# A change to a kernel

A Trainium2 kernel in raw Bass. Each change is traced through the code before it is run; then its result is given, and at the end why.

## The inputs

The reference program's inputs, by name, type and shape:

~~~text
x: float32 [3125, 128]
src: int32 [100000]
dst: int32 [100000]
L0_gnn_W1: float32 [128, 256]
L0_gnn_b1: float32 [256]
L0_gnn_W2: float32 [256, 128]
L0_gnn_b2: float32 [128]
L1_gnn_W1: float32 [128, 16]
L1_gnn_b1: float32 [16]
L1_gnn_W2: float32 [16, 128]
L1_gnn_b2: float32 [128]
L2_gnn_W: float32 [128, 128]
L2_gnn_att_src: float32 [4, 32]
L2_gnn_att_dst: float32 [4, 32]
L2_gnn_bias: float32 [128]
L2_gnn_W_res: float32 [128, 128]
L2_gnn_bn_gamma: float32 [128]
L2_gnn_bn_beta: float32 [128]
L2_gnn_bn_mean: float32 [128]
L2_gnn_bn_var: float32 [128]
L3_gnn_Wn: float32 [128, 128]
L3_gnn_bn: float32 [128]
L3_gnn_WQ: float32 [4, 128, 128]
L3_gnn_bQ: float32 [4, 128]
L3_gnn_WK: float32 [4, 128, 128]
L3_gnn_bK: float32 [4, 128]
L3_gnn_WV: float32 [4, 128, 128]
L3_gnn_bV: float32 [4, 128]
L3_gnn_WO: float32 [4, 128, 128]
L3_gnn_bO: float32 [4, 128]
L3_gnn_ln_g: float32 [4, 128]
L3_gnn_ln_b: float32 [4, 128]
L3_gnn_Wout: float32 [128, 128]
L3_gnn_bout: float32 [128]
~~~

## The kernel

This version passes the check below. Parts that the changes do not touch are left out, as marked.

~~~python
from contextlib import ExitStack
import numpy as np
import concourse.bass as bass
from concourse import mybir
FP32, BF16, FP16, I32 = mybir.dt.float32, mybir.dt.bfloat16, mybir.dt.float16, mybir.dt.int32
FP32R = mybir.dt.float32r
ALU = mybir.AluOpType
ACT = mybir.ActivationFunctionType
AX = mybir.AxisListType
N, E, D = 3125, 100000, 128
T = 125
NT = N // T
C4 = 4 * T
NC = (NT + 3) // 4
FULL = NT - 3 * NC
CHUNKS = [(T * (3 * c + min(c, FULL)), T * (3 * c + 3 + min(c + 1, FULL))) for c in range(NC)]
NO_EDGE = -1.0e30
TINY = 2.0 ** -60
EP = 128
SPAN = 12 * EP
ROWS = (E + SPAN - 1) // SPAN
NG = ROWS * SPAN // EP
LAST = E - (ROWS - 1) * SPAN
CELL, PAIRS = 25, N // 25
WIDTHS = (13, 12)
FIXED = 4
KPN = 2 * NG + FIXED
EXACT = 2048
HID = 16
D_PAD = 1000000
ROUND = 12582912.0
S_PAD = 100000000
class Marks:
    def __init__(self, sem):
        self.sem, self.n = sem, 0
    def inc(self, ins, by=1):
        ins.then_inc(self.sem, by)
        self.n += by
        return self.n
def chain(eng, marks, ins):
    eng.wait_ge(marks.sem, marks.inc(ins))
WIDE = T - T % 16
LANDED = 32
def load_rows(eng, out, in_, landed):
    eng.dma_start(out[0:WIDE], in_[0:WIDE]).then_inc(landed, 16)
# ... lines 46 to 51 left out
class Norm:
    def __init__(self, sem, name, stat, x, h, spare, relu=True, turn=0):
# ... lines 54 to 58 left out
    def scales(self, dve, m):
# ... lines 60 to 64 left out
        chain(dve, m, dve.tensor_tensor(half, half, half, ALU.mult))
        dve.tensor_scalar(mean, mean, 0.5, None, ALU.mult)
        chain(dve, m, dve.tensor_scalar(var, var, 1.0 / D, 1e-5, ALU.mult, ALU.add))
        dve.scalar_tensor_tensor(out=var, in0=half, scalar=0.25, in1=var, op0=ALU.mult, op1=ALU.add).then_inc(self.scales_ready, 1)
        dve.wait_ge(self.scalar_done, 1 + self.turn)
        chain(dve, m, dve.reciprocal(var, var))
        chain(dve, m, dve.scalar_tensor_tensor(out=shift, in0=mean, scalar=-1.0, in1=var, op0=ALU.mult, op1=ALU.mult))
# ... lines 72 to 76 left out
    def tile_by_act(self, act, t):
        return act.activation(self.h[:, t, :], self.x[:, t, :], ACT.Relu if self.relu else ACT.Identity,
                              bias=self.stat[:, 2, t:t + 1], scale=self.stat[:, 1, t:t + 1])
    def tile_by_dve(self, dve, t):
        return dve.tensor_scalar(self.h[:, t, :], self.x[:, t, :], self.stat[:, 0, t:t + 1], self.stat[:, 1, t:t + 1],
                                 ALU.subtract, ALU.mult)
# ... lines 83 to 103 left out
def prepare(nc, G):
    with ExitStack() as ctx:
        sb = lambda name, shape, dt=FP32: ctx.enter_context(nc.sbuf_tensor(name, shape, dt))
        ps = lambda name, shape, dt=FP32: ctx.enter_context(nc.psum_tensor(name, shape, dt))
        sem = lambda name: ctx.enter_context(nc.semaphore(name))
# ... lines 109 to 128 left out
        consts_ready = sem("consts_ready")
# ... lines 130 to 137 left out
        turned = sem("turned")
# ... lines 139 to 141 left out
        with nc.Block() as block:
            @block.sync
            def _(sp):
                full = (ROWS - 1) * SPAN
                sp.wait_ge(padded, 2)
                for here, name in ((d_i, "dst"), (s_i, "src")):
                    sp.dma_start(here[0:ROWS - 1, :], G[name][0:full].rearrange("(p n) -> p n", n=SPAN)).then_inc(edges_in, 16)
                    sp.dma_start(here[ROWS - 1:ROWS, 0:LAST], G[name][full:E].rearrange("(a n) -> a n", a=1)).then_inc(edges_in, 16)
# ... lines 150 to 160 left out
            def _(pool):
                pool.memset(d_i[:, :], D_PAD).then_inc(padded, 1)
                pool.memset(s_i[:, :], S_PAD).then_inc(padded, 1)
                pool.memset(ident[:, :], 0.0).then_inc(consts_ready, 1)
                pool.wait_ge(consts_ready, 1)
                pool.affine_select(out=ident[:, :], in_=ident[:, :], compare_op=ALU.not_equal, fill=1.0,
                                   base=0, pattern=[[-1, 128]], channel_multiplier=1).then_inc(consts_ready, 1)
                split = WIDTHS[0] * NT
                pool.iota(G["iota_key"][:, 0:split], [[1, NT], [NT, WIDTHS[0]]], base=0, channel_multiplier=0,
                          allow_small_or_imprecise_dtypes=True).then_inc(consts_ready, 1)
                pool.iota(G["iota_key"][:, split:], [[1, NT], [NT, WIDTHS[1]]], base=0, channel_multiplier=0,
                          allow_small_or_imprecise_dtypes=True).then_inc(consts_ready, 1)
                pool.iota(G["iota_t"][:, :], [[1, 128]], base=0, channel_multiplier=0,
                          allow_small_or_imprecise_dtypes=True).then_inc(consts_ready, 1)
                pool.iota(gidx[:, :], [[1, NG]], base=0, channel_multiplier=0,
                          allow_small_or_imprecise_dtypes=True).then_inc(consts_ready, 1)
                for k in range(4):
                    pool.iota(edge[k][:, :], [[0, 1]], base=bounds[k], channel_multiplier=CELL,
                              allow_small_or_imprecise_dtypes=True).then_inc(consts_ready, 1)
                pool.memset(G["tiny"][:, :], TINY).then_inc(consts_ready, 1)
                pool.memset(kp[:, NG:, :], -1.0).then_inc(consts_ready, 1)
                pool.memset(G["agg"][:, :], 0.0).then_inc(consts_ready, 1)
            @block.scalar
            def _(act):
                norm.scalar(act)
            @block.vector
            def _(dve):
                m = Marks(dve_done)
                dve.wait_ge(edges_in, 16 * 4)
                q12 = lambda t: t[:, :].rearrange("p (q n) -> p q n", q=12)
                chain(dve, m, dve.tensor_copy(d_f[:, :], d_i[:, :]))
                chain(dve, m, dve.tensor_reduce(gmm[:, 0, :], q12(d_f), AX.X, ALU.min))
                dve.tensor_reduce(gmm[:, 1, :], q12(d_f), AX.X, ALU.max).then_inc(mm_ready, 1)
                chain(dve, m, dve.tensor_copy(s_f[:, :], s_i[:, :]))
                chain(dve, m, dve.tensor_scalar(tile_f[:, :], s_f[:, :], 1.0 / T, 0.5 / T - 0.5, ALU.mult, ALU.add))
                chain(dve, m, dve.tensor_scalar(tile_f[:, :], tile_f[:, :], ROUND, None, ALU.add))
                chain(dve, m, dve.tensor_scalar(tile_f[:, :], tile_f[:, :], ROUND, None, ALU.subtract))
                chain(dve, m, dve.scalar_tensor_tensor(out=s_f[:, :], in0=tile_f[:, :], scalar=-float(T), in1=s_f[:, :],
                                                       op0=ALU.mult, op1=ALU.add))
                dve.scalar_tensor_tensor(out=d_f[:, :], in0=d_f[:, :], scalar=float(NT), in1=tile_f[:, :],
                                         op0=ALU.mult, op1=ALU.add).then_inc(keys_ready, 1)
                dve.wait_ge(consts_ready, 13)
                dve.wait_ge(mm_back, LANDED)
                for k, (low, high) in enumerate(((0, 1), (2, 3))):
                    chain(dve, m, dve.tensor_scalar(picked[0][:, :], rows[:, 1, :], edge[low][:, 0:1], 1000.0, ALU.is_lt, ALU.mult))
# ... lines 206 to 208 left out
                for k, (low, high) in enumerate(((0, 1), (2, 3))):
                    chain(dve, m, dve.tensor_scalar(picked[1][:, :], rows[:, 0, :], edge[high][:, 0:1], None, ALU.is_le))
                    chain(dve, m, dve.tensor_tensor(picked[1][:, :], picked[1][:, :], gidx[:, :], ALU.mult))
# ... lines 212 to 215 left out
                chain(dve, m, dve.tensor_scalar(tab[:, 2:3], tab[:, 2:3], float(FIXED + 1), None, ALU.max))
                dve.tensor_copy(tab_i[:, :], tab[:, :]).then_inc(tab_ready, 1)
                for k in range(4):
                    j, column = k // 2, k % 2
                    dve.wait_ge(turned, k + 1)
# ... lines 221 to 233 left out
                chain(dve, m, dve.tensor_scalar(groups[:, 0:1], groups[:, 0:1], float(EXACT // EP), float(NT - 1), ALU.is_gt, ALU.mult))
                dve.tensor_scalar(G["trips"][:, :], groups[:, 0:1], 1.0, None, ALU.add)
            @block.tensor
            def _(pe):
                pe.wait_ge(consts_ready, 2)
                pe.wait_ge(keys_ready, 1)
                for j in range(2):
                    for column, src in ((0, d_f), (1, s_f)):
# ... lines 242 to 245 left out
                        last.then_inc(turned, 1)
def build_counts(nc, G):
    SLOTS, RING, DIAGS = PAIRS // NT, 4, 5
# ... lines 249 to 260 left out
    with ExitStack() as ctx:
        sb = lambda name, shape, dt=FP32: ctx.enter_context(nc.sbuf_tensor(name, shape, dt))
        ps = lambda name, shape, dt=FP32: ctx.enter_context(nc.psum_tensor(name, shape, dt))
        sem = lambda name: ctx.enter_context(nc.semaphore(name))
        blk = [sb(f"blk{p}", [T, NT, T]) for p in range(2)]
        blk16 = G["pair16"]
        lnrow = [sb(f"lnrow{p}", [128, N]) for p in range(2)]
        crow = [sb(f"crow{p}", [T, N]) for p in range(3)]
        fixed = [sb(f"fixed{r}", [EP, 2, FIXED, 2]) for r in range(RING)]
        hot_key = [sb(f"hot_key{p}", [EP, FIXED, KEYS[0] + KEYS[1]], BF16) for p in range(2)]
        hot_place = [sb(f"hot_place{p}", [EP, 2, FIXED, 128], BF16) for p in range(2)]
        over_key = sb("over_key", [EP, KEYS[0] + KEYS[1]], BF16)
        over_place = sb("over_place", [EP, 2, 128], BF16)
        dtile = [sb(f"dtile{p}", [T, T]) for p in range(DIAGS)]
        deg_parts = sb("deg_parts", [T, NT, NC])
        win = [ps(f"win{k}", [T, 2, 512]) for k in range(2)]
        turn = [ps(f"turn{k}", [T, C4]) for k in range(2)]
        acc = [ps(f"acc{k}", [D, C4]) for k in range(2)]
        ranges, h, sums, ident, kp = G["ranges"], G["h"], G["agg"], G["ident"], G["kp"]
        fixed_in = [sem(f"fixed_in{r}") for r in range(RING)]
        hot_made = sem("hot_made")
        over_made = sem("over_made")
        over_used = sem("over_used")
        win_full = sem("win_full")
        win_read = sem("win_read")
        turn_ready = sem("turn_ready")
        crow_made = sem("crow_made")
        bank_read = sem("bank_read")
        bias_made = sem("bias_made")
        whole_out = sem("whole_out")
        whole_home = sem("whole_home")
        bias_out = [sem(f"bias_out{p}") for p in range(2)]
        cast_done = sem("cast_done")
        counts16_out = G["counts16_out"]
        part_filled = sem("part_filled")
        part_added = sem("part_added")
        diag_ready = sem("diag_ready")
        rows_cleared = sem("rows_cleared")
        pair_at = lambda s: (s // SLOTS, s % SLOTS)
        with nc.Block() as block:
            @block.sync
            def _(sp):
                low = [sp.alloc_register(f"fetch_low{k}") for k in range(2)]
                def fetch(s):
                    r = s % RING
                    if s >= RING:
                        sp.wait_ge(hot_made, 2 * (s - RING) + 2)
                    for k in range(2):
                        sp.reg_load(low[k], ranges[0:1, 3 * s + k:3 * s + k + 1])
                        at = sp.snap(low[k], min_val=0, max_val=NG)
                        sp.dma_start(fixed[r][:, k, :, :], kp[:, bass.ds(at, FIXED), :]).then_inc(fixed_in[r], 16)
                trips, landed = sp.alloc_register("whole_trips"), sp.alloc_register("whole_landed")
                sp.reg_load(trips, G["trips"][0:1, 0:1])
                sp.reg_mov(landed, 0)
                def counts_home(b):
                    sp.wait_ge(win_read, 2 * SLOTS * (b + 1))
                    with sp.Fori(0, sp.snap(trips, min_val=1, max_val=NT)) as j:
                        sp.dma_start(G["counts_dram"][bass.ds(j, 1), :, b * T:(b + 1) * T].rearrange("a s d -> s a d"),
                                     blk[b % 2][:, bass.ds(j, 1), :]).then_inc(whole_out, 16)
                        sp.reg_add(landed, landed, 16)
                def counts_landed():
                    sp.wait_ge(whole_out, sp.snap(landed, min_val=16, max_val=2 ** 24))
                    sp.sem_inc(whole_home, 1)
                def counts16_home(q):
                    sp.wait_ge(cast_done, SLOTS * min(2 * q + 2, NT))
                    sp.dma_start(G["counts16_dram"][q, :, :], blk16[q % 2][:, :, :].rearrange("p t d -> p (t d)")).then_inc(counts16_out[q % 2], 16)
                def bias_home(b):
                    sp.wait_ge(bias_made, b + 1)
                    sp.dma_start(G["bias_dram"][b, :, :], lnrow[b % 2][:, :]).then_inc(bias_out[b % 2], 16)
                for s in range(RING - 1):
                    fetch(s)
                for s in range(PAIRS + SLOTS):
                    b, k = pair_at(s)
                    if s + RING - 1 < PAIRS:
                        fetch(s + RING - 1)
                    if k == 0 and b >= 1:
                        counts_home(b - 1)
                    if k == 1 and b >= 2:
                        bias_home(b - 2)
                    if k == 3 and b >= 1:
                        counts_landed()
                    if k == 2 and b >= 3 and b % 2 == 1:
                        counts16_home((b - 3) // 2)
                    if s == RING:
                        G["load_dense_weights"](sp)
                counts16_home(NT // 2)
                bias_home(NT - 1)
# ... lines 348 to 350 left out
            def _(dve):
# ... lines 352 to 361 left out
                def hots(s):
# ... lines 363 to 366 left out
                    places(hot_place[p][:, :, :, :].rearrange("e k i n -> e (k i) n"),
                           twice(fixed[r][:, :, :, :].rearrange("e k i c -> e (k i) c")), 2 * FIXED)
                    for k in range(2):
                        keys = slice(KEY_AT[k], KEY_AT[k] + KEYS[k])
                        base = -float(NT * (CELL * s + k * WIDTHS[0]))
                        for i in range(FIXED):
                            last = dve.tensor_scalar(hot_key[p][:, i, keys], G["iota_key"][:, keys], fixed[r][:, k, i, 0:1], base,
                                                     ALU.subtract, ALU.is_equal)
                            if (k, i) in loads_at:
                                n, reg = loads_at[k, i]
                                dve.reg_load(reg, ranges[0:1, 3 * s + n:3 * s + n + 1])
                        last.then_inc(hot_made, 1)
                    with dve.Fori(FIXED, dve.snap(most, min_val=FIXED + 1, max_val=NG)) as j:
                        dve.wait_ge(over_used, dve.snap(turns, min_val=1, max_val=2 ** 24))
                        for k in range(2):
                            keys = slice(KEY_AT[k], KEY_AT[k] + KEYS[k])
                            base = -float(NT * (CELL * s + k * WIDTHS[0]))
                            at = bass.ds(dve.snap(low[k], min_val=0, max_val=NG) + j, 1)
                            places(over_place[:, k:k + 1, :], twice(kp[:, at, :]), 1)
                            last = dve.tensor_scalar(over_key[:, keys], G["iota_key"][:, keys], kp[:, at, 0:1].rearrange("e a c -> e (a c)"), base,
                                                     ALU.subtract, ALU.is_equal)
                        last.then_inc(over_made, 1)
                        dve.reg_add(turns, turns, 1)
                def masked(b):
                    here = lnrow[b % 2][0:T, :]
                    dve.wait_ge(bank_read, NC * (b + 1))
                    dve.scalar_tensor_tensor(out=here, in0=here, scalar=-NO_EDGE, in1=here, op0=ALU.mult, op1=ALU.min
                                             ).then_inc(bias_made, 1)
                hots(0)
                for s in range(PAIRS + SLOTS):
                    b, k = pair_at(s)
                    if s + 1 < PAIRS:
                        hots(s + 1)
                    if k == 0 and b >= 2:
                        masked(b - 2)
                    for q, c in sums_at(b, k):
                        a, z = CHUNKS[c]
                        dve.wait_ge(part_filled, NC * q + c + 1)
                        if q:
                            dve.wait_ge(part_added, NC * (q - 1) + c + 1)
                        dve.tensor_tensor(sums[:, a:z], sums[:, a:z], acc[(NC * q + c) % 2][:, 0:z - a], ALU.add).then_inc(part_added, 1)
                masked(NT - 1)
                dve.tensor_reduce(G["deg"][:, :], deg_parts[:, :, :], AX.X, ALU.add)
            @block.tensor
            def _(pe):
                most = pe.alloc_register("over_most")
                turns = pe.alloc_register("over_turns")
                pe.reg_mov(turns, 1)
                pe.sem_inc(over_used, 1)
                def count(s):
                    p = s % 2
                    if s >= 2:
                        pe.wait_ge(win_read, 2 * (s - 2) + 2)
                    for k in range(2):
                        keys = slice(KEY_AT[k], KEY_AT[k] + KEYS[k])
                        pe.wait_ge(hot_made, 2 * s + k + 1)
                        for i in range(FIXED - 1):
                            pe.matmul(win[p][:, k, 0:KEYS[k]], hot_place[p][:, k, i, 0:T], hot_key[p][:, i, keys], start=(i == 0), stop=False)
                    pe.reg_load(most, ranges[0:1, 3 * s + 2:3 * s + 3])
                    with pe.Fori(FIXED, pe.snap(most, min_val=FIXED + 1, max_val=NG)) as _:
                        pe.wait_ge(over_made, pe.snap(turns, min_val=1, max_val=2 ** 24))
# ... lines 428 to 432 left out
                    for k in range(2):
                        keys = slice(KEY_AT[k], KEY_AT[k] + KEYS[k])
                        pe.matmul(win[p][:, k, 0:KEYS[k]], hot_place[p][:, k, FIXED - 1, 0:T], hot_key[p][:, FIXED - 1, keys],
                                  start=False, stop=True).then_inc(win_full, 1)
                for s in range(PAIRS + SLOTS):
# ... lines 438 to 440 left out
                    if b >= 1:
                        if k == 0:
                            pe.wait_ge(win_read, 2 * SLOTS * b)
                        for c in TURN_AT[k]:
                            a, z = CHUNKS[c]
                            unit = NC * (b - 1) + c
                            if unit >= 2:
                                pe.wait_ge(bank_read, unit - 1)
# ... lines 449 to 468 left out
            def _(act):
                act.preload_act_table(ACT.Ln)
                act.wait_ge(rows_cleared, 4)
                for s in range(PAIRS + SLOTS):
# ... lines 473 to 478 left out
                            act.wait_ge(whole_home, b - 1)
                        for j in range(2):
                            first = CELL * k + j * WIDTHS[0]
                            act.wait_ge(win_full, 2 * s + j + 1)
                            act.activation(blk[b % 2][:, :, first:first + WIDTHS[j]],
                                           win[s % 2][:, j, 0:KEYS[j]].rearrange("s (t d) -> s t d", t=NT), ACT.Copy).then_inc(win_read, 1)
                    if b >= 1:
                        g = b - 1
                        for c in TURN_AT[k]:
                            a, z = CHUNKS[c]
                            unit = NC * g + c
                            if c == 0 and g >= 2:
                                act.wait_ge(bias_out[g % 2], 16 * (g // 2))
                            if c == 0 and g >= 3:
                                act.wait_ge(part_filled, NC * ((g - 3) // 2 + 1))
                            turned = turn[unit % 2][:, 0:z - a]
                            act.wait_ge(turn_ready, unit + 1)
                            act.activation(crow[g % 3][:, a:z], turned, ACT.Copy, accum_out=deg_parts[:, g, c:c + 1]).then_inc(crow_made, 1)
                            act.activation(lnrow[g % 2][0:T, a:z], turned, ACT.Ln, bias=G["tiny"][0:T, :], scale=2.0).then_inc(bank_read, 1)
                        q, half = g // 2, g % 2
                        if k == 0:
                            act.wait_ge(win_read, 2 * SLOTS * b)
                            if half == 0 and q >= 2:
                                act.wait_ge(counts16_out[q % 2], 16 * (q // 2))
                        part = slice(NT // SLOTS * k, NT // SLOTS * (k + 1))
                        act.activation(blk16[q % 2][0:T, part, half * T:(half + 1) * T], blk[g % 2][:, part, :], ACT.Copy, scale=0.5).then_inc(cast_done, 1)
            @block.gpsimd
            def _(pool):
                for n, rows in enumerate((lnrow[0][96:128, :], lnrow[1][96:128, :], blk16[0][96:128, :, :], blk16[1][96:128, :, :])):
                    if n:
                        pool.wait_ge(rows_cleared, n)
                    pool.memset(rows, 0.0).then_inc(rows_cleared, 1)
                for b in range(NT):
                    pool.wait_ge(win_read, 2 * SLOTS * (b + 1))
                    if b >= DIAGS:
                        before = b - DIAGS
                        c = next(k for k in range(NC) if before in tiles_of(k))
                        pool.wait_ge(part_filled, NC * (before // 2) + c + 1)
                    one = dtile[b % DIAGS][:, :]
                    pool.tensor_tensor(one, blk[b % 2][:, b, :], ident[0:T, 0:T], ALU.mult).then_inc(diag_ready, 1)
# ... lines 519 to 529 left out
        before = q - len(self.tiles)
# ... lines 531 to 571 left out
def act_columns(act, banks, name, out, rows=128, func=None, bias=None, scale=1.0):
    for c, (a, z) in enumerate(CHUNKS):
        bank = banks.full(act, name, c)
        if bias is None:
            last = act.activation(out[:, a:z], bank[0:rows, 0:z - a], func or ACT.Copy, scale=scale)
        else:
            last = act.activation(out[:, a:z], bank[0:rows, 0:z - a], func or ACT.Identity, bias=bias, scale=scale)
# ... lines 579 to 601 left out
def layers_0_1(nc, G):
# ... lines 603 to 606 left out
    with ExitStack() as ctx:
        sb = lambda name, shape, dt=FP32: ctx.enter_context(nc.sbuf_tensor(name, shape, dt))
        sem = lambda name: ctx.enter_context(nc.semaphore(name))
# ... lines 610 to 674 left out
        with ExitStack() as mlp:
# ... lines 676 to 685 left out
            with nc.Block() as block:
# ... lines 687 to 735 left out
                def _(act):
# ... lines 737 to 739 left out
                    for c, (a, z) in enumerate(CHUNKS):
                        for j in range(2):
                            bank = banks.full(act, f"hid{c}", j)
                            act.activation(hid[j][:, a:z], bank[:, 0:z - a], ACT.Relu, bias=b1[:, j:j + 1]).then_inc(banks.read["act"], 1)
# ... lines 744 to 757 left out
                def _(dve):
# ... lines 759 to 767 left out
                    chain(dve, m, dve.tensor_scalar(pick[:, :], pick[:, :], 2.0, None, ALU.mult))
                    dve.wait_ge(deg_root, 1)
                    chain(dve, m, dve.reciprocal(G["dinv"][:, :], G["dinv"][:, :]))
                    for c in range(NC + 1):
                        if c < NC:
                            ts = tiles_of(c)
                            bank = banks.full(dve, f"mlp{c}", 0)
                            here = x[:, ts[0]:ts[-1] + 1, :]
                            dve.tensor_tensor(here, here, rows_view(bank, c, D), ALU.add).then_inc(banks.read["dve"], 1)
# ... lines 777 to 786 left out
                    dve.tensor_tensor(u[:, :, :], bank[0:T, 0:NT * HID].rearrange("p (t d) -> p t d", d=HID),
                                      each(G["dinv"][:, :], everything, HID), ALU.mult).then_inc(banks.read["dve"], 1)
# ... lines 789 to 791 left out
        with ExitStack() as convs:
# ... lines 793 to 796 left out
            sum_ps = [convs.enter_context(nc.psum_tensor(f"conv_sum{c}", [128, 2 * TWO], FP32)) for c in range(NS)]
# ... lines 798 to 800 left out
            with nc.Block() as block:
# ... lines 802 to 868 left out
                def _(dve):
# ... lines 870 to 874 left out
                    def rest(r):
                        with dve.Fori(0, dve.snap(n, min_val=1, max_val=NT)) as j:
                            dve.wait_ge(whole_in, dve.snap(landed, min_val=1, max_val=2 ** 24))
                            dve.tensor_scalar(rounded[:, :], whole, 0.5, None, ALU.mult).then_inc(whole_cast, 1)
# ... lines 879 to 881 left out
                            dve.scalar_tensor_tensor(out=beyond[:, :], in0=whole, scalar=0.5, in1=rounded[:, :],
                                                     op0=ALU.mult, op1=ALU.subtract).then_inc(rest_made, 1)
# ... lines 884 to 886 left out
                    def propagated(r, e):
                        ts = tiles_in(ends[r][e])
                        here = conv[:, ts, :]
                        turned = sum_ps[ends[r][e]][0:T, 0:(ts.stop - ts.start) * HID].rearrange("p (t d) -> p t d", d=HID)
                        dve.wait_ge(rows_turned, NS * r + e + 1)
                        chain(dve, m, dve.tensor_tensor(here, turned, u[:, ts, :], ALU.add))
                        chain(dve, m, dve.tensor_tensor(here, here, each(dinv, ts, HID), ALU.mult))
                        return ts, here
                    rest(0)
                    for e in range(NS):
                        ts, here = propagated(0, e)
                        chain(dve, m, dve.tensor_tensor(here, here, every(cb1[:, :], ts, HID), ALU.add))
                        chain(dve, m, dve.tensor_scalar(here, here, 0.0, None, ALU.max))
                        chain(dve, m, dve.tensor_tensor(u[:, ts, :], here, each(dinv, ts, HID), ALU.mult))
                        last = in_pieces(dve, m, ts, 1, here)
# ... lines 902 to 908 left out
        with ExitStack() as soft:
# ... lines 910 to 913 left out
            with nc.Block() as block:
# ... lines 915 to 920 left out
                def _(act):
# ... lines 922 to 925 left out
                    act.activation(small[:, 1, :], small[:, 1, :], ACT.Ln).then_inc(soft_out, 1)
# ... lines 927 to 948 left out
def graph_attention(nc, G):
    HEADS, CH, SLOPE, EPS = 4, 32, 0.2, 1e-5
    LN2 = float(np.log(2.0))
    PIECES = ((0, 8), (8, 16), (16, 24), (24, 25))
    NP, RING, LAG = len(PIECES), 3, 2
    UNITS, SET = HEADS * NT, 4
    with ExitStack() as ctx:
        sem = lambda name: ctx.enter_context(nc.semaphore(name))
        sbo = lambda name, shape, dt=FP32: ctx.enter_context(nc.sbuf_tensor(name, shape, dt))
        x, h, ident = G["x"], G["h"], G["ident"]
        res = sbo("res", [T, NT, D])
        vals = G["h_mem"][:, 0:NT * D].rearrange("p (t h w) -> p t h w", t=NT, h=HEADS)
        a_own = sbo("a_own", [T, NT, 2 * HEADS])
        a_dst = sbo("a_dst", [T, NT, HEADS])
        own = sbo("own", [T, NT, HEADS])
        neg_own = sbo("neg_own", [T, NT, HEADS])
        neg = sbo("neg", [T, NT, HEADS])
        den = sbo("den", [T, NT, HEADS])
        sums = G["agg"][0:T, 0:NT * D].rearrange("p (t h w) -> p t h w", t=NT, h=HEADS)
        with ExitStack() as pre:
# ... lines 969 to 983 left out
            with nc.Block() as block:
# ... lines 985 to 1024 left out
                def _(dve):
# ... lines 1026 to 1032 left out
                    dve.tensor_scalar(line_of(1), src, SLOPE, None, ALU.mult).then_inc(lines_made, 1)
                    dve.wait_ge(lines_made, 1)
                    chain(dve, m, dve.tensor_scalar(a_dst[:, :, :], dst, 1.0 - SLOPE, None, ALU.mult))
                    chain(dve, m, dve.tensor_tensor(own[:, :, :], src, a_dst[:, :, :], ALU.add))
                    chain(dve, m, dve.scalar_tensor_tensor(out=own[:, :, :], in0=src, scalar=SLOPE, in1=own[:, :, :],
                                                           op0=ALU.mult, op1=ALU.max))
                    chain(dve, m, dve.tensor_scalar(own[:, :, :], own[:, :, :], LN2, None, ALU.add))
                    dve.tensor_scalar(neg_own[:, :, :], own[:, :, :], -1.0, None, ALU.mult)
# ... lines 1041 to 1045 left out
        with ExitStack() as loop:
            sb = lambda name, shape, dt=FP32: loop.enter_context(nc.sbuf_tensor(name, shape, dt))
            line = [sb(f"line{g}", [T, 2, N]) for g in range(2)]
            bias = [sb(f"bias{p}", [128, N]) for p in range(2)]
# ... lines 1050 to 1054 left out
            sum_ps = loop.enter_context(nc.psum_tensor("gsum", [T, SET, CH], FP32))
# ... lines 1056 to 1076 left out
            with nc.Block() as block:
                @block.sync
                def _(sp):
# ... lines 1080 to 1085 left out
                    def load_bias(i):
                        if i >= 2:
                            sp.wait_ge(max_done, after[(i - 2) // NT, (i - 2) % NT, 1])
                        sp.dma_start(bias[i % 2][:, :], G["bias_dram"][i % NT, :, :]).then_inc(bias_in[i % 2], 16)
# ... lines 1090 to 1101 left out
                def _(dve):
# ... lines 1103 to 1109 left out
                    def maximum(n):
# ... lines 1111 to 1114 left out
                        here = row[n % RING][:, :]
                        dve.tensor_tensor_reduce(out=here, in0=here, in1=bias[i % 2][0:T, :], scale=1.0, scalar=-3.0e38,
                                                 op0=ALU.add, op1=ALU.max, accum_out=top[n % 2][:, :]).then_inc(max_done, 1)
                        dve.wait_ge(max_done, n + 1)
                        dve.scalar_tensor_tensor(out=neg[:, b, k:k + 1], in0=top[n % 2][:, :], scalar=-1.0, in1=neg_own[:, b, k:k + 1],
                                                 op0=ALU.mult, op1=ALU.min).then_inc(neg_done, 1)
# ... lines 1121 to 1130 left out
                def _(act):
                    act.preload_act_table(ACT.Exp)
                    for n in range(UNITS + 2):
                        if n < UNITS:
                            half, b, g, k = unit(n)
                            act.wait_ge(neg_done, n + 1)
                            act.activation(row[n % RING][:, :], row[n % RING][:, :], ACT.Exp, bias=neg[:, b, k:k + 1],
# ... lines 1138 to 1153 left out
                        if n >= 2 and (n - 1) % SET == 0:
# ... lines 1155 to 1157 left out
                            while e < SET:
                                half, b, g, k = unit(SET * u + e)
                                wide = 2 if e + 1 < SET and unit(SET * u + e + 1) == (half, b, g + 1, k + 1) else 1
                                last = act.activation(sums[:, b, k:k + wide, :], sum_ps[:, e:e + wide, :], ACT.Copy)
# ... lines 1162 to 1206 left out
        with ExitStack() as post:
# ... lines 1208 to 1218 left out
            with nc.Block() as block:
                @block.sync
                def _(sp):
                    for k, name in enumerate(("bias", "bn_gamma", "bn_beta", "bn_mean", "bn_var")):
# ... lines 1223 to 1233 left out
                def _(dve):
# ... lines 1235 to 1243 left out
                    for k in range(HEADS):
                        chain(dve, m, dve.tensor_tensor(w4[:, :, k, :], vals[:, :, k, :],
                                                        own[:, :, k].unsqueeze(2).broadcast_to([T, NT, CH]), ALU.mult))
                        chain(dve, m, dve.tensor_tensor(w4[:, :, k, :], w4[:, :, k, :], sums[:, :, k, :], ALU.add))
                        chain(dve, m, dve.tensor_tensor(w4[:, :, k, :], w4[:, :, k, :],
                                                        total[:, :, k].unsqueeze(2).broadcast_to([T, NT, CH]), ALU.mult))
                    chain(dve, m, dve.tensor_tensor(work[:, :, :], work[:, :, :], res[:, :, :], ALU.add))
                    bias, gamma, beta, mean, root = (rows[:, k, :] for k in range(5))
                    dve.wait_ge(root_out, 1)
                    chain(dve, m, dve.tensor_tensor(bias, bias, mean, ALU.subtract))
                    chain(dve, m, dve.reciprocal(root, root))
                    chain(dve, m, dve.tensor_tensor(gamma, gamma, root, ALU.mult))
                    chain(dve, m, dve.tensor_tensor(bias, bias, gamma, ALU.mult))
                    chain(dve, m, dve.tensor_tensor(beta, beta, bias, ALU.add))
                    chain(dve, m, dve.tensor_tensor(work[:, :, :], work[:, :, :], every(1), ALU.mult))
# ... lines 1259 to 1265 left out
def transformer(nc, G):
# ... lines 1267 to 1274 left out
    with ExitStack() as ctx:
        sbo = lambda name, shape, dt=FP32: ctx.enter_context(nc.sbuf_tensor(name, shape, dt))
        x, h, ident, agg = G["x"], G["h"], G["ident"], G["agg"]
        cols = sbo("cols3", [128, N])
        q_mem = sbo("q_mem", [128, NT * D])
        q, work = q_mem[:, 0:N], q_mem[0:T, :].rearrange("p (t d) -> p t d", d=D)
        parts = sbo("parts3", [T, NT, 6])
        row = [x[:, :, :].rearrange("p t d -> p (t d)")[:, 0:N], agg[0:T, 0:N], *(sbo(f"arow{k}", [T, N])[:, :] for k in range(2))]
        wcol = [sbo(f"awcol{k}", [T, 2, 2 * HALF], FP32R) for k in range(W_BUFFERS)]
        den = sbo("den3", [T, NT])
        stat = sbo("stat3", [T, 4, NT])
        w = sbo("w3", [D, 4, D])
        bq = sbo("bq", [D, 2])
        affine = sbo("affine", [D, 2])
        rows = sbo("rows3", [T, 4, D])
        k_high = sbo("k_high", [D, N + 1], FP32R)
        k_low = sbo("k_low", [D, N + 1], FP32R)
        vals_high = sbo("vals_high", [T, NT, D], FP32R)
        vals_low = sbo("vals_low", [T, NT, D], FP32R)
        bias = [sbo(f"abias{p}", [128, N]) for p in range(2)]
# ... lines 1295 to 1307 left out
        with ExitStack() as pre:
# ... lines 1309 to 1314 left out
            with nc.Block() as block:
# ... lines 1316 to 1342 left out
                def _(act):
                    act_columns(act, banks, "h", q)
                    act.wait_ge(first_in, 16 * 3)
                    act_columns(act, banks, "cols", cols, bias=bn[:, :])
                @block.vector
                def _(dve):
                    dve.wait_ge(first_in, 16 * 3)
                    dve.tensor_tensor(x[:, :, :], x[:, :, :], bout[:, :].unsqueeze(1).broadcast_to([T, NT, D]), ALU.add).then_inc(x_made, 1)
                    for c in range(NC):
                        ts = tiles_of(c)
                        bank = banks.full(dve, "rows", c)
                        dve.tensor_copy(h[:, ts[0]:ts[-1] + 1, :], rows_view(bank, c, D)).then_inc(banks.read["dve"], 1)
        kept = {}
        def sem(name):
            if name not in kept:
                kept[name] = ctx.enter_context(nc.semaphore(f"l3_{name}"))
            return kept[name]
        ps = lambda name: ctx.enter_context(nc.psum_tensor(name, [128, 512], FP32))
        q_high = [sbo(f"q_high{p}", [D, T], FP32R) for p in range(2)]
        q_low = [sbo(f"q_low{p}", [D, T], FP32R) for p in range(2)]
        top = [sbo(f"atop{k}", [T, NC]) for k in range(4)]
        neg = [sbo(f"aneg{k}", [T, 1]) for k in range(4)]
        expsum = [sbo(f"expsum{k}", [T, 2, NC]) for k in range(2)]
        message = [sbo(f"message{p}", [D, 2 * T]) for p in range(2)]
        s_ps = [ps(f"scores{k}") for k in range(S_BANKS)]
        turned_ps = [ps(f"aturned{k}") for k in range(T_BANKS)]
        sum_ps = [ps(f"asum{p}") for p in range(2)]
        stages = []
        for l in range(LAYERS):
            stages += [(f"k{l}", NC, "dve"), (f"q{l}", NC, "act"), (f"v{l}", NC, "dve"), (f"normed{l}", NC, "act")]
        stages += [("node_out", NC, "dve")]
        banks = Banks([*turned_ps, sum_ps[1]], sem("filled"), {who: sem(f"read_{who}") for who in ("act", "dve")}, stages)
        bias_in = [sem(f"abias_in{p}") for p in range(2)]
        loaded, x_in, stored = sem("ahead_in"), sem("x_in"), sem("out_stored")
        scaled, high_made, v_made, v_rounded = sem("bq_scaled"), sem("k_high_made"), sem("v_made"), sem("v_rounded")
        q_staged, shift_made, residual_done = sem("q_staged"), sem("shift_made"), sem("residual_done")
        scores_ready, scores_read = sem("scores_ready"), sem("scores_read")
        max_done, exp_done = sem("amax_done"), sem("aexp_done")
        den_made, out_ready, out_read, residual_added = sem("den_made"), sem("out_ready"), sem("out_read"), sem("residual_added")
        sum_ready, sum_read, msg_high = sem("asum_ready"), sem("asum_read"), sem("msg_high")
        turned_ready, high_copied, low_made = sem("aturned_ready"), sem("awhigh_copied"), sem("awlow_made")
        post_marks = Marks(sem("post_dve"))
# ... lines 1385 to 1431 left out
        def turned(P, e, u):
# ... lines 1433 to 1435 left out
        with nc.Block() as block:
            @block.sync
            def _(sp):
# ... lines 1439 to 1450 left out
                def load_bias(b, p):
                    sp.dma_start(bias[p][:, :], G["bias_dram"][b, :, :]).then_inc(bias_in[p], 16)
# ... lines 1453 to 1484 left out
            def _(pool):
                one = lambda k: rows[:, k, :].unsqueeze(1)
                def layer(l):
# ... lines 1488 to 1490 left out
                    def step(b, p, static=False):
# ... lines 1492 to 1502 left out
                        here = h[:, bass.ds(b, 1), :]
                        pool.tensor_tensor(here, here, one(GAIN), ALU.mult).then_inc(residual_done, 1)
# ... lines 1505 to 1507 left out
                        pool.tensor_tensor(here, here, one(SHIFT), ALU.add).then_inc(residual_done, 1)
# ... lines 1509 to 1607 left out
            def _(act):
                def project(l):
                    if l:
                        act.wait_ge(loaded, ahead_loads(l - 1))
                    for c, (a, z) in enumerate(CHUNKS):
                        bank = banks.full(act, f"k{l}", c)
                        act.activation(k_high[:, a:z], bank[:, 0:z - a], ACT.Identity, bias=bq[:, 1:2]).then_inc(high_made, 1)
                    act.wait_ge(scaled, l + 1)
                    act_columns(act, banks, f"q{l}", q, bias=bq[:, 0:1], scale=SCALE)
                def attend(l):
                    act.preload_act_table(ACT.Exp)
                    def exponential(P, e, half, c):
# ... lines 1620 to 1625 left out
                        act.activation(row[k][:, a:z], row[k][:, a:z], ACT.Exp, bias=neg[k][:, :],
                                       accum_out=expsum[e][:, half, c:c + 1]).then_inc(exp_done, 1)
# ... lines 1628 to 1630 left out
                    def step(P, e):
                        for u in units(P):
                            act.wait_ge(turned_ready, unit_no(P, u) + (1 + TURNED_AHEAD + LAYER_UNITS * l))
                            act.activation(operand(P, e, u, 0), turned(P, e, u), ACT.Copy).then_inc(high_copied, 1)
# ... lines 1635 to 1651 left out
                def leave(l):
                    norms[l].root(act)
                    def evacuate(c):
                        a, z = CHUNKS[c]
                        bank = banks.full(act, f"normed{l}", c)
                        act.activation(cols[:, a:z], bank[:, 0:z - a], ACT.Identity, bias=affine[:, 1:2], scale=affine[:, 0:1]
                                       ).then_inc(banks.read["act"], 1)
                    act.wait_ge(loaded, ahead_loads(l))
                    done = 0
                    for n, t in enumerate(t for t in range(NT) if owner[t] == "act"):
                        norms[l].tile_by_act(act, t).then_inc(normed["act"], 1)
                        if n:
                            evacuate(done)
                            done += 1
                    for c in range(done, NC):
                        evacuate(c)
                for l in range(LAYERS):
                    project(l)
                    attend(l)
                    leave(l)
            @block.vector
            def _(dve):
                dve.sem_inc(scores_read, NC)
                dve.sem_inc(sum_read, SUMS_AHEAD)
                dve.sem_inc(out_read, SUMS_AHEAD)
                dve.sem_inc(low_made, LOW_AHEAD)
                def project(l):
                    if l:
                        dve.wait_ge(loaded, ahead_loads(l - 1))
                    dve.tensor_scalar(bq[:, 0:1], bq[:, 0:1], SCALE, None, ALU.mult).then_inc(scaled, 1)
                    for c, (a, z) in enumerate(CHUNKS):
                        bank = banks.full(dve, f"k{l}", c)
                        dve.wait_ge(high_made, NC * l + c + 1)
                        dve.scalar_tensor_tensor(out=k_low[:, a:z], in0=bank[:, 0:z - a], scalar=bq[:, 1:2],
                                                 in1=k_high[:, a:z].bitcast(FP32), op0=ALU.add, op1=ALU.subtract
                                                 ).then_inc(banks.read["dve"], 1)
                def low_values(l, c):
                    ts = tiles_of(c)
                    part = slice(ts[0], ts[-1] + 1)
                    dve.wait_ge(v_rounded, NC * l + c + 1)
# ... lines 1692 to 1701 left out
                def attend(l):
                    def maximum(P, e, half, c):
# ... lines 1704 to 1712 left out
                        dve.tensor_tensor_reduce(out=row[k][:, a:z], in0=s_ps[(NC * half + c) % S_BANKS][0:T, 0:z - a], in1=bias[half][0:T, a:z],
                                                 scale=1.0, scalar=-3.0e38, op0=ALU.add, op1=ALU.max,
# ... lines 1715 to 1719 left out
                    def low_part(P, e, u):
                        dve.wait_ge(high_copied, unit_no(P, u) + (1 + LAYER_UNITS * l))
                        dve.tensor_tensor(operand(P, e, u, 1), turned(P, e, u), operand(P, e, u, 0).bitcast(FP32), ALU.subtract
                                          ).then_inc(low_made, 1)
                    def finish(P, e):
# ... lines 1725 to 1727 left out
                        dve.tensor_reduce(mine.unsqueeze(2), expsum[e][:, 1:2, :] if single(P) else expsum[e][:, :, :], AX.X, ALU.add).then_inc(den_made, 1)
# ... lines 1729 to 1733 left out
                        dve.tensor_tensor(mine, mine, G["has_in"][:, blocks_of(P)], ALU.mult).then_inc(den_made, 1)
# ... lines 1735 to 1737 left out
                    def residual(P, e):
# ... lines 1739 to 1742 left out
                        for n, half in enumerate(halves(P)):
                            b = bass.ds(block_of(P, half), 1)
                            last = dve.scalar_tensor_tensor(out=work[:, b, :], in0=sum_ps[e][0:T, n * D:(n + 1) * D].unsqueeze(1), scalar=den[:, b],
                                                            in1=h[:, b, :], op0=ALU.mult, op1=ALU.add).then_inc(residual_added, 1)
# ... lines 1747 to 1767 left out
                    chain(dve, post_marks, residual(LAST_PAIR, 0))
                def leave(l):
                    norms[l].scales(dve, post_marks)
# ... lines 1771 to 1778 left out
                for c in range(NC):
                    ts = tiles_of(c)
                    bank = banks.full(dve, "node_out", c)
                    here = x[:, ts[0]:ts[-1] + 1, :]
                    dve.tensor_tensor(here, here, rows_view(bank, c, D), ALU.add).then_inc(banks.read["dve"], 1)
# ... lines 1784 to 1791 left out
def program(nc, ins, out):
    with ExitStack() as ctx:
        sb = lambda name, shape, dt=FP32: ctx.enter_context(nc.sbuf_tensor(name, shape, dt))
        dram = lambda name, shape, dt=FP32: nc.dram_tensor(name, shape, dt).ap()
        G = dict(ins)
# ... lines 1797 to 1801 left out
        G["deg"] = sb("deg", [T, NT])
        G["ident"] = sb("ident", [128, 128])
        G["trips"] = sb("trips", [1, 1], I32)
        G["dinv"] = sb("dinv", [T, NT])
        G["has_in"] = sb("has_in", [T, NT])
        G["passed"] = ctx.enter_context(nc.semaphore("passed"))
        G["counts_dram"] = dram("counts_dram", [NT, T, N])
        G["counts16_dram"] = dram("counts16_dram", [(NT + 1) // 2, 128, NT * 2 * T], FP16)
        G["bias_dram"] = dram("bias_dram", [NT, 128, N])
        G["x_dram"] = dram("x_dram", [T, NT * D])
        G["lines_dram"] = dram("lines_dram", [2, 4 * NT, T])
        dense = ExitStack()
        dense_memory(nc, dense, G)
        with ExitStack() as edges:
            se = lambda name, shape, dt=FP32: edges.enter_context(nc.sbuf_tensor(name, shape, dt))
            G["kp"] = se("kp", [EP, KPN, 2])
            G["ranges"] = se("ranges", [1, 3 * PAIRS], I32)
            G["iota_key"] = se("iota_key", [EP, WIDTHS[0] * NT + WIDTHS[1] * NT], FP16)
            G["iota_t"] = se("iota_t", [EP, 128], FP16)
            G["tiny"] = se("tiny", [128, 1])
            G["mm_dram"] = dram("mm_dram", [2, NG])
            G["tab_dram"] = dram("tab_dram", [PAIRS, 3], I32)
            prepare(nc, G)
            build_counts(nc, G)
        layers_0_1(nc, G)
        dense.close()
        graph_attention(nc, G)
        transformer(nc, G)
def kernel(**inputs):
    from concourse import bacc
    from concourse.bass_utils import run_bass_kernel_spmd
    nc = bacc.Bacc("TRN2", target_bir_lowering=False, num_devices=1)
    arrays, ins = {}, {}
    for name in INPUTS:
        a = np.ascontiguousarray(inputs[name])
        arrays["in_" + name] = a
        ins[name] = nc.dram_tensor("in_" + name, a.shape, mybir.dt.from_np(a.dtype), kind="ExternalInput").ap()
    out = nc.dram_tensor("out", (N, D), FP32, kind="ExternalOutput").ap()
    program(nc, ins, out)
    return run_bass_kernel_spmd(nc, [arrays], core_ids=[0]).results[0]["out"]
~~~

## The check

Each version is built for the chip and then run in the instruction-level simulator with its race detector on. The run must end, and the outputs must be finite and agree with the reference within bounds. A version can fail by a data race, a semaphore race, a deadlock, NaN or inf, wrong values, a read of memory that it has not written, or a refusal by the build. The simulator fills memory that was never written with NaN and refuses most reads of bytes that still belong to an earlier tile. The race detector takes semaphore waits and drains, with what follows from them, as order. Queue order serves between TensorE's matmuls and transposes, except in the row-tile case below; on another engine it does not order a compute instruction's write after an earlier compute instruction's read, whatever the distance. It also counts as data races, when nothing orders them, two engines on one PSUM bank and 32-partition quadrant, reads included; two matmuls from different row tiles of one tiling mode into one bank and quadrant; and two Pool instructions in which different Q7 cores both read or both write the same 16 partitions, the cores being counted from each operand's start partition. A wait on an engine's compute instruction covers its earlier compute instructions. Most reads of SBUF or PSUM bytes last written under another tensor's name are refused, padding included.

## Change 1, to the kernel above

~~~diff
--- before.py
+++ after.py
@@ -14,8 +14,7 @@
 NC = (NT + 3) // 4
 FULL = NT - 3 * NC
 CHUNKS = [(T * (3 * c + min(c, FULL)), T * (3 * c + 3 + min(c + 1, FULL))) for c in range(NC)]
-NO_EDGE = -1.0e30
-TINY = 2.0 ** -60
+EMPTY_ROW = 1.0e-30
 EP = 128
 SPAN = 12 * EP
 ROWS = (E + SPAN - 1) // SPAN
@@ -177,7 +176,7 @@
                 for k in range(4):
                     pool.iota(edge[k][:, :], [[0, 1]], base=bounds[k], channel_multiplier=CELL,
                               allow_small_or_imprecise_dtypes=True).then_inc(consts_ready, 1)
-                pool.memset(G["tiny"][:, :], TINY).then_inc(consts_ready, 1)
+                pool.memset(G["nought"][:, :], 0.0).then_inc(consts_ready, 1)
                 pool.memset(kp[:, NG:, :], -1.0).then_inc(consts_ready, 1)
                 pool.memset(G["agg"][:, :], 0.0).then_inc(consts_ready, 1)
             @block.scalar
@@ -286,7 +285,6 @@
         turn_ready = sem("turn_ready")
         crow_made = sem("crow_made")
         bank_read = sem("bank_read")
-        bias_made = sem("bias_made")
         whole_out = sem("whole_out")
         whole_home = sem("whole_home")
         bias_out = [sem(f"bias_out{p}") for p in range(2)]
@@ -325,7 +323,7 @@
                     sp.wait_ge(cast_done, SLOTS * min(2 * q + 2, NT))
                     sp.dma_start(G["counts16_dram"][q, :, :], blk16[q % 2][:, :, :].rearrange("p t d -> p (t d)")).then_inc(counts16_out[q % 2], 16)
                 def bias_home(b):
-                    sp.wait_ge(bias_made, b + 1)
+                    sp.wait_ge(bank_read, NC * (b + 1))
                     sp.dma_start(G["bias_dram"][b, :, :], lnrow[b % 2][:, :]).then_inc(bias_out[b % 2], 16)
                 for s in range(RING - 1):
                     fetch(s)
@@ -387,25 +385,17 @@
                                                      ALU.subtract, ALU.is_equal)
                         last.then_inc(over_made, 1)
                         dve.reg_add(turns, turns, 1)
-                def masked(b):
-                    here = lnrow[b % 2][0:T, :]
-                    dve.wait_ge(bank_read, NC * (b + 1))
-                    dve.scalar_tensor_tensor(out=here, in0=here, scalar=-NO_EDGE, in1=here, op0=ALU.mult, op1=ALU.min
-                                             ).then_inc(bias_made, 1)
                 hots(0)
                 for s in range(PAIRS + SLOTS):
                     b, k = pair_at(s)
                     if s + 1 < PAIRS:
                         hots(s + 1)
-                    if k == 0 and b >= 2:
-                        masked(b - 2)
                     for q, c in sums_at(b, k):
                         a, z = CHUNKS[c]
                         dve.wait_ge(part_filled, NC * q + c + 1)
                         if q:
                             dve.wait_ge(part_added, NC * (q - 1) + c + 1)
                         dve.tensor_tensor(sums[:, a:z], sums[:, a:z], acc[(NC * q + c) % 2][:, 0:z - a], ALU.add).then_inc(part_added, 1)
-                masked(NT - 1)
                 dve.tensor_reduce(G["deg"][:, :], deg_parts[:, :, :], AX.X, ALU.add)
             @block.tensor
             def _(pe):
@@ -494,7 +484,7 @@
                             turned = turn[unit % 2][:, 0:z - a]
                             act.wait_ge(turn_ready, unit + 1)
                             act.activation(crow[g % 3][:, a:z], turned, ACT.Copy, accum_out=deg_parts[:, g, c:c + 1]).then_inc(crow_made, 1)
-                            act.activation(lnrow[g % 2][0:T, a:z], turned, ACT.Ln, bias=G["tiny"][0:T, :], scale=2.0).then_inc(bank_read, 1)
+                            act.activation(lnrow[g % 2][0:T, a:z], turned, ACT.Ln, bias=G["nought"][0:T, :], scale=2.0).then_inc(bank_read, 1)
                         q, half = g // 2, g % 2
                         if k == 0:
                             act.wait_ge(win_read, 2 * SLOTS * b)
@@ -1362,7 +1352,7 @@
         q_low = [sbo(f"q_low{p}", [D, T], FP32R) for p in range(2)]
         top = [sbo(f"atop{k}", [T, NC]) for k in range(4)]
         neg = [sbo(f"aneg{k}", [T, 1]) for k in range(4)]
-        expsum = [sbo(f"expsum{k}", [T, 2, NC]) for k in range(2)]
+        expsum = [sbo(f"expsum{k}", [T, 2, NC + 1]) for k in range(2)]
         message = [sbo(f"message{p}", [D, 2 * T]) for p in range(2)]
         s_ps = [ps(f"scores{k}") for k in range(S_BANKS)]
         turned_ps = [ps(f"aturned{k}") for k in range(T_BANKS)]
@@ -1671,6 +1661,9 @@
                     leave(l)
             @block.vector
             def _(dve):
+                for sums in expsum:
+                    last = dve.memset(sums[:, :, NC:], EMPTY_ROW)
+                chain(dve, post_marks, last)
                 dve.sem_inc(scores_read, NC)
                 dve.sem_inc(sum_read, SUMS_AHEAD)
                 dve.sem_inc(out_read, SUMS_AHEAD)
@@ -1818,7 +1811,7 @@
             G["ranges"] = se("ranges", [1, 3 * PAIRS], I32)
             G["iota_key"] = se("iota_key", [EP, WIDTHS[0] * NT + WIDTHS[1] * NT], FP16)
             G["iota_t"] = se("iota_t", [EP, 128], FP16)
-            G["tiny"] = se("tiny", [128, 1])
+            G["nought"] = se("nought", [128, 1])
             G["mm_dram"] = dram("mm_dram", [2, NG])
             G["tab_dram"] = dram("tab_dram", [PAIRS, 3], I32)
             prepare(nc, G)
~~~

### Trace

1. Hunks in diff order.
 - Constants: `NO_EDGE` and `TINY` go, `EMPTY_ROW = 1.0e-30` comes.
 - `prepare`, Pool: the memset of `G["tiny"]` becomes a memset of `G["nought"]` to 0.0, with the same increment of `consts_ready`.
 - `build_counts`: semaphore `bias_made` goes.
 - `bias_home(b)` waits `bank_read >= NC*(b+1)` in place of `bias_made >= b+1`; buffer `lnrow[b % 2]`.
 - VectorE: `masked` and its two calls go, and with them the waits on `bank_read`.
 - ScalarE: the Ln takes `G["nought"]` as its bias.
 - `transformer`: `expsum` becomes `[T, 2, NC + 1]`; VectorE memsets column NC of both and chains on `post_marks`.
 - `program`: `tiny` [128, 1] is renamed `nought`.

2. Constants: N = 3125, T = 125, NT = 25, NC = 28 // 4 = 7, FULL = 25 - 21 = 4, PAIRS = 125, SLOTS = 5. The loops run 130 steps, with b from 0 to 25.

3. `nought`: is it written before its first read? Pool writes all 128 rows in `prepare`. The increment is kept, so the count is 2 (ident) + 2 + 1 + 1 + 4 + 3 = 13, which matches `dve.wait_ge(consts_ready, 13)`. VectorE passes that wait inside the block, before the next block's ScalarE reads `G["nought"][0:T, :]`. A [T, 1] SBUF fp32 bias is the same kind of operand as before. This closes.

4. `bias_home`: does the new wait cover every byte sent? Rows 0:125 of `lnrow[g % 2]` come from seven Ln instructions per group, each with `.then_inc(bank_read, 1)`. For b = 0 the wait is 7, for b = 12 it is 91, for b = 24 it is 175 = 7*25, the full total. ScalarE alone increments `bank_read`. The trailing rows 125:128 come from Pool's memset of `lnrow[0][96:128, :]`; ScalarE begins with `act.wait_ge(rows_cleared, 4)`, so the Ln increments follow all four memsets. Covered.

5. Can `lnrow` be overwritten while its DMA reads it? Group g = 2 reuses `lnrow[0]` after `act.wait_ge(bias_out[g % 2], 16 * (g // 2))`, that is 16, the full count of DMA 0. At g = 24 the wait is 192 = 16*12, after groups 0, 2, ..., 22. The VectorE writer between them is gone, so no other writer is left.

6. Can SP stall? `bias_home(b-2)` is issued at k = 1 of block b. Group b-2 is turned in block b-1. At b = 2 it needs 7 increments from block 1, which need the counts of block 0 and PE's turns, neither waiting on a later SP fetch beyond the ring. Formerly the mask came at block b, k = 0 of VectorE, a later point than the new one. ScalarE's wait for g = 2 falls at b = 3, after SP's b = 2, k = 1. The last `bias_home(24)` follows the loop, when 175 is reachable. No cycle appears in the printed lines.

7. The removed wait in `masked(NT - 1)` was `bank_read >= 175`, and just after it stands `dve.tensor_reduce(G["deg"][:, :], deg_parts[:, :, :], AX.X, ALU.add)`. Who orders the ScalarE accumulator writes before it now? `deg_parts[:, g, c]` is written by the Copy that also writes `crow[g % 3][:, a:z]` and increments `crow_made`. VectorE's last additions wait `part_filled >= NC*q + c + 1`. The indices show what q is: ScalarE at g = 3 reuses `crow[0]` after `NC * ((g - 3) // 2 + 1)` = 7, so unit q = 0 consumes groups 0 and 1, and the last, q = 12, consumes group 24.

8. So a fill of (12, c) takes `crow[0]` of group 24, chunk c, and VectorE must have waited 7*12 + 7 = 91 before adding the last one. The chain is Copy (24, c) to `crow_made`, PE, `part_filled`, VectorE. PE's wait on `crow_made` and the table `sums_at` lie in left-out lines. Still, `crow_made` has no reader among the printed lines, `crow` is the operand of those fills, and the additions have no place other than this loop before the reduce. A PE wait for the last Copy covers ScalarE's earlier Copies, so all of `deg_parts` is ordered. The suspicion closes as far as the printed lines reach.

9. Did `masked` order anything else on VectorE? The key buffers are kept by waits in `hots`, partly left out; the overflow pair has `over_used`; each `acc` read has its own `part_filled`. The mask throttled only once per block and two blocks behind, too loose to protect buffers of parity 2 per step.

10. Values: what does Ln give for an empty pair? The counts are sums of products of 0 and 1, and an absent edge is exactly 0, so the argument is 2*0 + 0 = 0. The Trainium skill's activation page says ±0 after the affine goes to the function's own special result; it does not state Ln's value. The natural one is -inf. An actual edge gives the log as before, 2^-60 being below rounding; formerly `min(x*1e30, x)` kept values of 0 and above. Thus the bias is now -inf where it was about -4e31.

11. Graph attention: `in0 + bias` with finite in0 gives -inf, and the max is seeded with `scalar=-3.0e38`. A row without edges gives top = -3e38; then -1 * top = 3e38, and `op1=ALU.min` with `neg_own` leaves `neg_own`, finite. The Exp of -inf plus a finite bias is 0 by the skill's special results for Exp. No -inf minus -inf and no 0 * inf occurs; `scale=1.0` keeps -inf.

12. Transformer: a chunk without edges gives `top` = -3e38 instead of -inf, by the same seed `scalar=-3.0e38`. For a row with an edge the maximum is finite and its Exp contributes 1. For an empty row the shift becomes at most 3e38, and -inf + 3e38 = -inf, so Exp gives 0 and all chunk sums are 0. Formerly such a row summed ones. Would the reciprocal now be of 0, and inf times `has_in` = 0 be NaN? The reduce reads `expsum[e][:, :, :]` or `expsum[e][:, 1:2, :]`, each including column 7, so the sum is 2e-30 or 1e-30. The reciprocal is at most 1e30, finite, and times 0 gives 0. A row with an edge sums to at least 1, where 1e-30 vanishes.

13. The combination of `top` into `neg` is in left-out lines 1715 to 1719; its inputs are all finite, so a negated maximum stays finite.

14. The new memsets: both halves of column 7, both buffers, on VectorE ahead of `attend`. ScalarE writes `c:c + 1` with c at most 6, so bytes are disjoint. `chain(dve, post_marks, last)` waits for the second memset, and a wait covers the engine's earlier ones, so the first is done too. The reduce comes later on the same engine. `Marks` counts in `self.n`, so later chained waits move up by one along with the increments. The loop name `sums` shadows nothing read in the printed VectorE code of `transformer`. Growth is 8 bytes per buffer and partition.

15. Weighing: no printed line leaves a race, a starved wait or an unwritten read. The riskiest access is the `deg_parts` reduce, closed by the `part_filled` waits fed from `crow`. The second risk is -inf travelling through `bias_dram`; it meets only additions, a seeded max and Exp, and the empty row is caught by `EMPTY_ROW`. What remains is a simulator that objects to an intermediate inf, which would be E, since the stated check speaks of outputs. The forecast is a pass.

Verdict before the run: it passes the check (chance of passing: 66 in 100).

### Result

The version produced NaN or inf.

~~~text
NonfiniteError: dt.float32@turn0_set:[[500, 125], [1, 500]]_acted has 61842 nonfinite elements, 98.9472%
~~~

## Trying a fix

Step 10 derives the fault and step 15 names the objection: an edgeless pair makes Ln(2*0 + 0) = -inf. The message is Ln's read of `turn0`, 125 partitions by 500 columns, so 61842 of 62500 results (98.9472%) are absent edges. Ln needs a positive bias.

~~~diff
--- before.py
+++ after.py
@@ -16,4 +16,5 @@
 CHUNKS = [(T * (3 * c + min(c, FULL)), T * (3 * c + 3 + min(c + 1, FULL))) for c in range(NC)]
 EMPTY_ROW = 1.0e-30
+TINY = 2.0 ** -60
 EP = 128
 SPAN = 12 * EP
@@ -177,5 +178,5 @@
                     pool.iota(edge[k][:, :], [[0, 1]], base=bounds[k], channel_multiplier=CELL,
                               allow_small_or_imprecise_dtypes=True).then_inc(consts_ready, 1)
-                pool.memset(G["nought"][:, :], 0.0).then_inc(consts_ready, 1)
+                pool.memset(G["nought"][:, :], TINY).then_inc(consts_ready, 1)
                 pool.memset(kp[:, NG:, :], -1.0).then_inc(consts_ready, 1)
                 pool.memset(G["agg"][:, :], 0.0).then_inc(consts_ready, 1)
~~~

An absent edge now gets ln(2^-60), about -41.6, and an edge keeps its logarithm, so every Ln result is finite, still without `masked`. An empty transformer row sums to at least about 1 and `has_in` zeroes it; counts and space stay. The risk is leakage: each absent edge weighs about 1e-18 times the exponential of its score difference, harmless unless scores spread by some 25 or more. Absolute waits on `post_marks` in left-out lines are a smaller risk. Chance of passing: 77 in 100.

The patched version passed the check.

The run confirms that every Ln result is finite and the outputs stay within bounds on the check's data; the patched version was not run on a chip. It cures the fault with no added order and keeps `masked` out. It gives up the hard mask: an absent edge weighs about 1e-18 before score differences, not zero, and larger spreads are untested. `nought` is now a misnomer. The `EMPTY_ROW` column looks needless too, if the left-out lines 1715 to 1719 take each row's shift from its largest chunk maximum; no run here tries it.

## Why change 1 failed

The deciding rule comes from the message: in this check the result of an activation must be finite when it is made, whatever later instructions do with it. Before the change `bias=G["tiny"][0:T, :]` kept the smallest result at about -41.6, and `masked` then multiplied it to about -4e31, which is finite.

On a chip the case is open: the Trainium skill says ±0 goes to a special result of the function, and no run here shows which one Ln gives.

The trace in hindsight. Step 10 found the value, "The natural one is -inf", and step 15 named the danger, but then dismissed it: "which would be E, since the stated check speaks of outputs". That was assumed. The check also lists "NaN or inf" among the failures without limiting it to the outputs, so an intermediate infinity was not excluded. The Ln line with a zero bias would have settled it: nearly every pair has no edge, so the infinity is met in the first block turned, on every schedule.

Steps 11 and 12 carried the infinity through the softmaxes to show that the outputs stay finite. That is beside the point, and no run tested it: the failing version stopped earlier, and the patched version makes no infinity there. Step 12 also errs in "the sum is 2e-30 or 1e-30": the reduce over `AX.X` sums each half by itself, so each half of an empty row would get 1e-30, never 2e-30; its bound of 1e30 on the reciprocal is unaffected. Step 8 closed the order of `deg_parts` partly by inference about `crow`; the patched version keeps that order without the waits of `masked`, and its pass bears the step out.

The recounts hold: 13 increments of `consts_ready`, 7, 91 and 175 for `bank_read`, 192 for `bias_out`.

To carry over. When a change drops the small bias under a Ln, or takes -inf as a mask, evaluate the function at an input of 0 and judge that instruction's own result against a check that refuses inf on the way, before following it to the outputs.
